# A change to a kernel

A Trainium2 kernel in raw Bass. Each change is traced through the code before it is run; then its result is given, and at the end why.

## The inputs

From the reference program:

~~~python
kernel_name = 'mk_decoder_preln_d1_seqx_r4_095a4c'
~~~

The reference program's inputs, by name, type and shape:

~~~text
x: float32 [4, 1024, 256]
ctx_1024: float32 [4, 77, 256]
L0_attn_qkv_w: float32 [768, 256]
L0_attn_qkv_b: float32 [768]
L0_attn_out_w: float32 [256, 256]
L0_attn_out_b: float32 [256]
L0_xattn_Wq: float32 [256, 256]
L0_xattn_bq: float32 [256]
L0_xattn_Wk: float32 [256, 256]
L0_xattn_bk: float32 [256]
L0_xattn_Wv: float32 [256, 256]
L0_xattn_bv: float32 [256]
L0_xattn_Wo: float32 [256, 256]
L0_xattn_bo: float32 [256]
L0_ffn_W_router: float32 [256, 8]
L0_ffn_b_router: float32 [8]
L0_ffn_W1: float32 [8, 256, 1024]
L0_ffn_b1: float32 [8, 1024]
L0_ffn_W2: float32 [8, 1024, 256]
L0_ffn_b2: float32 [8, 256]
~~~

## The kernel

This version passes the check below. Parts that the changes do not touch are left out, as marked.

~~~python
from collections import Counter
from contextlib import ExitStack
import numpy as np
import concourse.bass as bass
from concourse import mybir
F32 = mybir.dt.float32
F32R = mybir.dt.float32r
F16 = mybir.dt.float16
I32 = mybir.dt.int32
ALU = mybir.AluOpType
ACT = mybir.ActivationFunctionType
AX = mybir.AxisListType
P = 128
NB, S, D = 4, 1024, 256
NH, DH = 16, 16
CTX = 77
NE, FF = 8, 1024
TOPK = 2
EPS = 1e-5
NT = S // P
DC = D // P
FC = FF // P
BANK = 512
NCH = S // BANK
HG = 4
NG = NH // HG
LAST = NB * NG - 1
HROWS = 64
TOK = NB * S
NTT = TOK // P
NBLK = (TOK * TOPK) // P + NE - 1
REGION = TOK + P
NIDLE = NE - 1
NROW = NE * REGION + NIDLE * P
VW = DH + 1
CT = 32
TOKEN, CODE, SECOND, MORE = range(D, D + 4)
SENT = D + 4
NSUB = S // (2 * P)
MAX_ROW = 2 * NSUB
NSET = 3
NSCORE, NSIDE = 3, 3
NPROB = 6
PLACES = 5 * NCH * NT
MAXIMA_END = PLACES - 8
NX, NY = 4, 2
DVE_PART = 3 * FC // 4
WHOLE, FORE, AFT = (0, NT), (0, NT // 2), (NT // 2, NT)
EMPTIED = {"max": "maxed", "max_turn": "nrow", "turn": "turned", "proj": "low", "vproj": "values",
# ... lines 50 to 53 left out
    def __init__(self):
        self.steps = []
        self.ring = []
        self.place = {}
        self.free = {}
        self.number = {}
        self.counts = Counter()
    def add(self, *step):
        self.counts[step[0]] += 1
        self.number[step] = self.counts[step[0]]
        self.steps.append(step)
        if step[0] in EMPTIED:
            self.place[step] = len(self.ring)
            self.ring.append(step)
    def upto(self, *step):
        return self.number[step]
    def bank(self, *step):
        return NSCORE + self.place[step] % NSIDE
    def emptier(self, *step):
        at = self.place[step] - NSIDE
        return (EMPTIED[self.ring[at][0]], *self.ring[at][1:]) if at >= 0 else None
def pause(steps):
    for _ in range(steps):
        yield
def plan():
    p = Plan()
    add = p.add
    users = [None, None]
    def layer_norm(which, b, tiles):
        for tt in range(*tiles):
            add("stats", which, b, tt)
            yield
        add("aggr", which, b, tiles)
        add("rstd", which, b, tiles)
        yield from pause(2)
        add("shift", which, b, tiles)
        for tt in range(*tiles):
            add("norm", which, b, tt)
            yield
    def turn(which, b, tiles):
        for c in range(DC):
            for four in range(tiles[0] // 4, tiles[1] // 4):
                if c == 0 and users[four]:
                    p.free["turned", which, b, c, four] = users[four]
                add("turn", which, b, c, four)
                add("turned", which, b, c, four)
                yield
        yield
    def prepare(b):
        yield from layer_norm("pre", b, WHOLE)
        if b:
            add("fetch", b - 1, "sum")
        yield from turn("pre", b, WHOLE)
        while b and now["unit"] < spread_unit.get(NG * b - 1, NB * S) + 20:
            yield
        if b == 0:
            add("scale_q")
        for mo in range(DC):
            for a in range(2):
                for ch in range(NCH):
                    for kind in ("proj", "high", "low"):
                        add(kind, b, mo, a, ch)
                    if a == 1 and ch == NCH - 1:
                        split.add((b, mo))
                        spread_when_ready()
                    yield
        for two in range(NT // 2):
            add("vproj", b, two)
            add("values", b, two)
            yield
        users[:] = [("vproj", b, NT // 2 - 1)] * NCH
# ... lines 125 to 131 left out
        for which in range(2):
# ... lines 133 to 155 left out
        yield from turn("on", b, tiles)
# ... lines 157 to 204 left out
        add("rows", b, tiles)
# ... lines 206 to 213 left out
    def background():
        for b in range(NB):
            if b:
                yield from complete(b - 1, WHOLE)
            if b + 1 < NB:
                yield from prepare(b + 1)
            if b == NB - 1:
                while ("on", LAST, 0) not in p.number:
                    yield
                yield from complete(b, FORE)
            while now["ended"] < NG * (b + 1):
                yield
    def spread_when_ready():
        while now["spread"] < NB * NG:
            G = now["spread"]
            if (G >= NSET and now["ended"] <= G - NSET) or (G // NG, G % NG * HG // 8) not in split:
                return
            add("spread", G)
            spread_unit[G] = now["unit"]
            now["spread"] += 1
    def row_maxima(G):
        for hh in range(HG):
            for qt in range(NT):
                for kc in range(NCH):
                    add("max", G, hh, qt, kc)
                    add("maxed", G, hh, qt, kc)
                    yield
        add("nmax", G)
        add("max_turn", G)
        add("nrow", G)
        add("max_rows", G)
        yield
    def finish(G, ch):
        add("av", G, ch)
        yield
        add("av_turn", G, ch)
        yield
        add("on", G, ch)
    def step_on(parts):
        if parts and next(parts[0], "end") == "end":
            parts.pop(0)
    now = {"unit": 0, "ended": 0, "spread": 0}
    split, spread_unit = set(), {}
    opening = prepare(0)
    for _ in range(NT + 3):
# ... lines 259 to 261 left out
    for _ in opening:
        pass
    back = context_products()
    next(back)
    add("late_in")
    for i, _ in enumerate(row_maxima(0)):
        if i % 2:
            next(back, None)
    later = background()
    add("route_setup")
    def behind():
        if next(back, "end") == "end":
            next(later, None)
    closing = []
    for G in range(NB * NG):
        maxima = row_maxima(G + 1) if G < LAST else iter(())
        places = [0, 0]
        def between(where):
            places[0] += 1
            if places[0] * (HG * NT * NCH) > places[1] * MAXIMA_END:
                places[1] += 1
                next(maxima, None)
            step_on(closing)
            if where in (1, 2, 3):
                behind()
        def unit(ch, kt, hh):
            add("score", G, ch, kt, hh)
            now["unit"] += 1
        waiting, mine = [], []
        for ch in range(NCH):
            for kt in range(NT):
                unit(ch, kt, 0)
# ... lines 294 to 312 left out
                add("exp", G, ch, kt, 3)
                waiting.append((ch, kt))
                between(2)
                step_on(mine)
        add("attend", G, *waiting.pop(0))
        now["ended"] += 1
        closing = mine + [finish(G, NCH - 1)]
        for _ in maxima:
            pass
        spread_when_ready()
        if G < LAST:
            add("prefetch", G)
    for part in closing:
        for _ in part:
# ... lines 327 to 329 left out
    while parts:
        parts = [part for part in parts if next(part, "end") != "end"]
    return p
PREFETCH = {LAST - 3: [("w1", n) for n in range(5)], LAST - 2: [("w1", n) for n in range(5, 8)],
            LAST - 1: [("w2", n) for n in range(3)],
            LAST: [("w2", n) for n in range(3, 8)] + [("b1", None), ("b2", None)]}
NWEIGHTS = sum(len(parts) for parts in PREFETCH.values())
def build(nc, t):
    p = plan()
    with ExitStack() as ctx:
        names = ["x0_in0", "x0_in1", "x0_in2", "x0_in3", "x_in", "proj_in", "special_in", "special_out", "late_in",
                 "context_in", "max_rows", "stored", "scattered", "idle_zeroed", "weights_in", "added",
                 "first_set", "filled", "k_zeros", "chain", "specials_rounded", "slopes_done", "zeroed", "route_in",
                 "zero_at", "blocks_known", "xi_turned", "xiT_made", "act_w1", "dve_w1", "w2_high", "w2_low_dve",
                 "w2_low_pool", "up_fore", "up_aft", "hid_fore", "hid_aft", "hid_high", "hid_low", "down", "yo_made"]
        names += [f"spread{i}_{pair}" for i in range(NSET) for pair in range(HG // 2)]
        names += [f"slots_in{i}" for i in range(NX)]
        names = sorted({*names, *p.counts})
        sem = {n: ctx.enter_context(nc.semaphore(n)) for n in names}
        ps = ctx.enter_context(nc.psum_tensor("ps", [P, 8, BANK], F32))
        dram = lambda name, shape: nc.dram_tensor(name, shape, F32, kind="Internal").ap()
# ... lines 351 to 353 left out
        sb = lambda name, shape, dt=F32: ctx.enter_context(nc.sbuf_tensor(name, shape, dt))
        ident = sb("ident", [P, P])
# ... lines 356 to 361 left out
        with ExitStack() as stack:
            sb = lambda name, shape, dt=F32: stack.enter_context(nc.sbuf_tensor(name, shape, dt))
# ... lines 364 to 367 left out
            vt[0] = sb("values0", [P, NT, NH * VW + CT - VW])
            qa, ka = [None] * NSET, [None] * NSET
            for i in (1, 2, 0):
                qa[i] = sb(f"stacked_q{i}", [P, HG // 2, S], F32R)
                ka[i] = sb(f"stacked_k{i}", [P, HG, S], F32R)
            prob = sb("prob", [P, NPROB, BANK])
            vt[1] = sb("values1", [P, NT, NH * VW + CT - VW])
            xr = sb("xr", [P, NT, D])
            xn = sb("xn", [P, NT, SENT])
            xT = sb("xT", [P, DC, S])
            on = sb("on", [P, NT, D])
            av = sb("av", [P, BANK])
            sc = sb("sc", [P, NT, CTX])
            pT = sb("pT", [CTX, BANK])
            wo, xwo = sb("wo", [P, DC, D]), sb("xwo", [P, DC, D])
            bqk = sb("bqk", [P, 2, DC])
            bv_all, bo_all, xbo_all = (sb(n, [P, D]) for n in ("bv_all", "bo_all", "xbo_all"))
            wr, br_all = sb("wr", [P, DC, NE]), sb("br_all", [P, NE])
            slopes = sb("slopes", [P, NH, P], F16)
            ramps = sb("ramps", [P, 2, P], F16)
            ones_row = sb("ones_row", [1, P])
            minus_half = sb("minus_half", [P, NT])
            ctx_keys = sb("ctx_keys", [P, NB, DC, CTX])
            ctx_vals = sb("ctx_vals", [CTX, NB, D])
            ctx_bias = sb("ctx_bias", [1, NB, CTX])
            stats, mv = sb("stats_of", [P, NT, 6]), sb("mv", [P, NT, 2])
            varp, rstd, shift = sb("varp", [P, NT]), sb("rstd_of", [P, NT]), sb("shift_of", [P, NT])
            rden = sb("rden", [P, 4 * HG])
            rmax, nmax = sb("rmax", [P, HG * NT, NCH]), sb("nmax_of", [P, HG * NT])
            nrow = sb("nrow_of", [HG * NT, P], F32R)
            smax, ssum = sb("smax", [P, NT]), sb("ssum", [P, NT])
            earlier, every = sb("earlier", [P, P]), sb("every", [P, P])
# ... lines 400 to 408 left out
        with ExitStack() as stack:
            sb = lambda name, shape, dt=F32: stack.enter_context(nc.sbuf_tensor(name, shape, dt))
            w1 = sb("w1", [P, NE, DC, FF])
            w2 = sb("w2", [P, NE, FC, D])
            b1 = sb("b1", [P, NE, FC])
# ... lines 414 to 429 left out
        kround = qa[2][:, 0:2, :]
        qraw = on[0:DH, 0:4, :].rearrange("p a n -> p (a n)")
        qround = qa[1][0:DH, 0, :]
        ramp_in = on[:, 4, :].rearrange("p (a n) -> p a n", a=2)
        slope_in = sc[:, 0, 0:NH]
        NC = NB * CTX
        cw = [xn[:, 2 * i:2 * i + 2, 0:D] for i in range(3)]
        cx = xr[:, 0:NB, :]
# ... lines 438 to 444 left out
        ended, row = (idle[:, used + i * NBLK:used + (i + 1) * NBLK] for i in range(2))
# ... lines 446 to 448 left out
        unit_of = lambda G, ch, kt, hh: ((G * NCH + ch) * NT + kt) * HG + hh
        n_scatters = lambda b: 16 * TOPK * NT * (b + 1)
        last_of = lambda tiles: tiles[1] - 1
        block = ctx.enter_context(nc.Block())
        @block.sync
        def _(e):
            for i in range(NT // 2):
                e.dma_start(xr[:, 2 * i:2 * i + 2, :], x_rows(0)[:, 2 * i:2 * i + 2, :]).then_inc(sem[f"x0_in{i}"], 16)
            e.dma_start(ident[:, :], t["c_ident"]).then_inc(sem["proj_in"], 16)
            e.dma_start(wqkv[:, :, :], t["wqkv"].rearrange("(c p) n -> p c n", p=P)).then_inc(sem["proj_in"], 16)
            e.dma_start(bqk[:, :, :], t["bqk"]).then_inc(sem["proj_in"], 16)
            e.dma_start(bv_all[:, :], t["bv"].broadcast_to([P, D])).then_inc(sem["proj_in"], 16)
            for kind, *k in p.steps:
                if kind == "specials":
                    e.dma_start(kraw, t["c_kspec"].rearrange("(a p) n -> p a n", p=P)).then_inc(sem["special_in"], 16)
                    e.dma_start(qraw, t["c_qspec"]).then_inc(sem["special_in"], 16)
                    e.dma_start(ramp_in, t["c_ramps"].rearrange("a p n -> p a n")).then_inc(sem["special_in"], 16)
                    e.dma_start(slope_in, t["c_slopes"].broadcast_to([P, NH])).then_inc(sem["special_in"], 16)
                    e.wait_ge(sem["specials_rounded"], 2)
                    e.dma_start(kspec_dram.rearrange("(a p) n -> p a n", p=P), kround.bitcast(F32)).then_inc(sem["special_out"], 16)
                    e.dma_start(qspec_dram, qround.bitcast(F32)).then_inc(sem["special_out"], 16)
                elif kind == "late_in":
                    e.dma_start(wo[:, :, :], t["wo"].rearrange("(c p) n -> p c n", p=P)).then_inc(sem["late_in"], 16)
                    e.dma_start(bo_all[:, :], t["bo"].broadcast_to([P, D])).then_inc(sem["late_in"], 16)
                    e.dma_start(xbo_all[:, :], t["xbo"].broadcast_to([P, D])).then_inc(sem["late_in"], 16)
                    e.dma_start(wr[:, :, :], t["wr"].rearrange("(c p) n -> p c n", p=P)).then_inc(sem["late_in"], 16)
                    e.dma_start(br_all[:, :], t["br"].broadcast_to([P, NE])).then_inc(sem["late_in"], 16)
                    e.dma_start(earlier[:, :], t["c_low"]).then_inc(sem["late_in"], 16)
                    e.dma_start(steps[:, :], t["c_first"]).then_inc(sem["late_in"], 16)
                elif kind == "route_setup":
                    e.wait_ge(sem["zeroed"], 1)
                    for n in range(NIDLE):
                        e.dma_start(rows_in[NE * REGION + n * P:NE * REGION + (n + 1) * P, :], no_rows[:, :]).then_inc(sem["idle_zeroed"], 16)
                    e.dma_start(t["out"][TOK:TOK + P, :], no_rows[:, 0:D]).then_inc(sem["idle_zeroed"], 16)
                elif kind == "spread":
                    G, = k
                    b, g, i = G // NG, G % NG, G % NSET
                    mo = g * HG // 8
                    e.wait_ge(sem["high"], p.upto("high", b, mo, 1, NCH - 1))
                    e.wait_ge(sem["low"], p.upto("low", b, mo, 1, NCH - 1))
                    if G >= NSET:
                        e.wait_ge(sem["attend"], attend_of(G - NSET, NCH - 1, NT - 1))
                    if G == 0:
                        e.wait_ge(sem["k_zeros"], 2 * NSET)
                        e.wait_ge(sem["special_out"], 32)
                        e.wait_ge(sem["slopes_done"], 1)
                    for hh in range(HG):
                        h = g * HG + hh
# ... lines 497 to 501 left out
                        for j in range(4):
                            rows = slice(base + DH * j, base + DH * (j + 1))
                            e.dma_start(qa[i][rows, hh // 2, :].bitcast(F32), q_rows[j]).then_inc(sem[f"spread{i}_{hh // 2}"], 16)
                            e.dma_start(ka[i][rows, hh, :].bitcast(F32), k_rows[j]).then_inc(sem[f"spread{i}_{hh // 2}"], 16)
                elif kind == "max_rows":
                    G, = k
                    e.wait_ge(sem["nrow"], G + 1)
# ... lines 509 to 516 left out
                elif kind == "prefetch" and k[0] in PREFETCH:
                    G, = k
# ... lines 519 to 524 left out
                            e.dma_start(w1[:, n, :, :], t["w1"][n].rearrange("(c p) f -> p c f", p=P)).then_inc(sem["weights_in"], 16)
                        elif name == "w2":
                            e.dma_start(w2[:, n, :, :], t["w2"][n].rearrange("(c p) f -> p c f", p=P)).then_inc(sem["weights_in"], 16)
                        elif name == "b1":
                            e.dma_start(b1[:, :, :], t["b1"]).then_inc(sem["weights_in"], 16)
                        else:
                            e.dma_start(b2_all[:, :, :].rearrange("p n f -> p (n f)"), t["b2"].broadcast_to([P, NE * D])).then_inc(sem["weights_in"], 16)
# ... lines 532 to 537 left out
            e.wait_ge(sem["idle_zeroed"], 16 * (NIDLE + 1 + NE))
            e.wait_ge(sem["attend"], attend_of(LAST, NCH - 1, NT - 1))
            e.wait_ge(sem["stored"], 16 * (NB + 1))
            for n in range(NBLK):
                if n >= NX:
                    e.wait_ge(sem["added"], 16 * (n - NX + 1))
                at = e.value_load(row_of[0:1, n:n + 1], min_val=0, max_val=NROW - P)
                e.dma_start(xi[n % NX][:, :], rows_in[bass.ds(at, P), :]).then_inc(sem[f"slots_in{n % NX}"], 16)
        @block.tensor
        def _(e):
            def side_bank(*step):
                before = p.emptier(*step)
                if before:
                    e.wait_ge(sem[before[0]], p.upto(*before))
                return p.bank(*step)
            for kind, *k in p.steps:
                if kind == "score":
                    G, ch, kt, hh = k
                    b, g, i, u = G // NG, G % NG, G % NSET, unit_of(*k)
# ... lines 557 to 560 left out
                    if u >= NSCORE:
                        e.wait_ge(sem["exp"], u - NSCORE + 1)
                    bank = u % NSCORE
                    m = e.matmul(ps[:, bank, :], ka[i][:, hh, kt * P:(kt + 1) * P],
                                 qa[i][:, hh // 2, ch * BANK:(ch + 1) * BANK], start=True, stop=True)
                    if kt // 4 == ch:
                        m = e.matmul(ps[:, bank, (kt % 4) * P:(kt % 4 + 1) * P], slopes[:, g * HG + hh, :], ramps[:, kt % 2, :],
                                     start=False, stop=True, skip_group_check=True)
                    m.then_inc(sem["score"], 1)
                elif kind == "attend":
                    G, ch, kt = k
                    b, g = G // NG, G % NG
                    if kt == 0 and G > 0:
                        e.wait_ge(sem["on"], p.upto("on", G - 1, ch))
                    e.wait_ge(sem["exp"], unit_of(G, ch, kt, HG - 1) + 1)
                    for hh in range(HG):
                        c0 = (g * HG + hh) * VW
# ... lines 578 to 586 left out
                elif kind == "max":
                    G, hh, qt, kc = k
                    g, i = G % NG, G % NSET
                    if (qt, kc) == (0, 0) and hh % 2 == 0:
                        e.wait_ge(sem[f"spread{i}_{hh // 2}"], spread_in(G))
                    if G == 0 and (hh, qt, kc) == (0, 0, 0):
                        e.wait_ge(sem["slopes_done"], 1)
                    bank = side_bank(kind, *k)
                    m = e.matmul(ps[:, bank, :], qa[i][:, hh // 2, qt * P:(qt + 1) * P],
                                 ka[i][:, hh, kc * BANK:(kc + 1) * BANK], start=True, stop=True)
                    if qt // 4 == kc:
                        m = e.matmul(ps[:, bank, (qt % 4) * P:(qt % 4 + 1) * P], slopes[:, g * HG + hh, :], ramps[:, 1 - qt % 2, :],
                                     start=False, stop=True, skip_group_check=True)
                    m.then_inc(sem["max"], 1)
                elif kind == "max_turn":
                    G, = k
                    e.wait_ge(sem["nmax"], G + 1)
                    bank = side_bank(kind, *k)
                    e.transpose(ps[0:HG * NT, bank, 0:P], nmax[:, :], ident[:, :]).then_inc(sem["max_turn"], 1)
                elif kind == "turn":
                    which, b, c, four = k
                    if which == "pre" and b == 0 and c == 0 and four == 0:
                        e.wait_ge(sem["proj_in"], 64)
                    if c == 0 and which == "on":
                        e.wait_ge(sem["on"], p.upto("on", NG * b + NG - 1, four))
                    elif c == 0:
                        e.wait_ge(sem["norm"], p.upto("norm", which, b, 4 * four + 3))
# ... lines 614 to 732 left out
            def turn_block(n):
                e.wait_ge(sem[f"slots_in{n % NX}"], 16 * (n // NX + 1))
                if n:
                    e.wait_ge(sem["xiT_made"], n)
                for c in range(DC):
                    m = e.transpose(ps[:, 0, c * P:(c + 1) * P], xi[n % NX][:, c * P:(c + 1) * P], ident[:, :])
                m.then_inc(sem["xi_turned"], 1)
# ... lines 740 to 753 left out
            def down(n):
                bank = 5 + n % 2
                e.wait_ge(sem["w2_low_dve"], n + 1)
                e.wait_ge(sem["w2_low_pool"], n + 1)
                e.wait_ge(sem["hid_low"], n + 1)
                if n >= 2:
                    e.wait_ge(sem["yo_made"], n - 1)
                products = ((hid_high, w2_high[n % 2]), (hid_high, w2_low), (hid_low, w2_high[n % 2]))
                for c in range(FC):
                    for i, (h, w) in enumerate(products):
                        m = e.matmul(ps[:, bank, 0:D], h[:, c, :], w[:, c, :], start=(c == 0 and i == 0), stop=(c == FC - 1 and i == 2))
                m.then_inc(sem["down"], 1)
# ... lines 766 to 837 left out
            def copy_block(n):
                e.wait_ge(sem["xi_turned"], n + 1)
                if n >= 2:
                    e.wait_ge(sem["up_aft"], n - 1)
                e.activation(xiT[n % 2][:, :, :].rearrange("p c n -> p (c n)"), ps[:, 0, 0:D], ACT.Copy).then_inc(sem["xiT_made"], 1)
            def pick_weights(n):
                expert[n] = e.value_load(expert_of[0:1, n:n + 1], min_val=0, max_val=NE - 1)
                if n >= 2:
                    e.wait_ge(sem["up_aft"], n - 1)
                e.activation(w1_now[n % 2][:, 0, :], w1[:, bass.ds(expert[n], 1), 0, :].rearrange("p a f -> p (a f)"), ACT.Copy).then_inc(sem["act_w1"], 1)
            def split_weights(n):
                if n >= 2:
                    e.wait_ge(sem["down"], n - 1)
                e.activation(w2_high[n % 2][:, :, :], w2[:, bass.ds(expert[n], 1), :, :].rearrange("p a c f -> p (a c) f"), ACT.Copy).then_inc(sem["w2_high"], 1)
            def hidden(n):
                e.wait_ge(sem["up_fore"], n + 1)
                if n >= 2:
                    e.wait_ge(sem["hid_low"], n - 1)
                for q in range(FC // 2):
                    m = e.activation(hidT[n % 2][:, q, :], ps[:, 1 + 2 * (n % 2), q * P:(q + 1) * P], ACT.Relu,
                                     bias=b1[:, bass.ds(expert[n], 1), q])
                m.then_inc(sem["hid_fore"], 1)
            def split_hidden(n):
                e.wait_ge(sem["hid_aft"], n + 1)
                e.wait_ge(sem["hid_fore"], n + 1)
                if n >= 1:
                    e.wait_ge(sem["down"], n)
                e.activation(hid_high[:, :, :], hidT[n % 2][:, :, :], ACT.Copy).then_inc(sem["hid_high"], 1)
# ... lines 866 to 885 left out
        def _(e):
            links = [0]
            def then(ins):
                links[0] += 1
                ins.then_inc(sem["chain"], 1)
                e.wait_ge(sem["chain"], links[0])
            e.memset(minus_half[:, :], -0.5)
            e.memset(ones_row[:, :], 1.0).then_inc(sem["first_set"], 1)
            for kind, *k in p.steps:
                if kind == "maxed":
                    G, hh, qt, kc = k
                    e.wait_ge(sem["max"], p.upto("max", *k))
                    e.tensor_reduce(rmax[:, hh * NT + qt, kc:kc + 1], ps[:, p.bank("max", *k), :], AX.X, ALU.max).then_inc(sem["maxed"], 1)
                elif kind == "nmax":
                    G, = k
                    e.wait_ge(sem["maxed"], HG * NT * NCH * (G + 1))
                    e.tensor_reduce(nmax[:, :], rmax[:, :, :], AX.X, ALU.max).then_inc(sem["nmax"], 1)
                elif kind == "nrow":
                    G, = k
                    e.wait_ge(sem["max_turn"], G + 1)
                    if G:
                        e.wait_ge(sem["max_rows"], 64 * G)
                    e.tensor_scalar(nrow[:, :], ps[0:HG * NT, p.bank("max_turn", G), 0:P], -1.0, None, ALU.mult).then_inc(sem["nrow"], 1)
                elif kind == "on":
                    G, ch = k
                    b, g = G // NG, G % NG
                    e.wait_ge(sem["av_turn"], p.upto("av_turn", G, ch))
                    if g == 0 and b:
                        e.wait_ge(sem["turn"], p.upto("turn", "on", b - 1, DC - 1, NCH - 1))
                    if G == LAST:
                        e.wait_ge(sem["on"], p.upto("on", G, ch) - 1)
                    heads = ps[:, 6 + ch, :].rearrange("p (n c) -> p n c", c=CT)
                    then(e.reciprocal(rden[:, :], heads[:, :, DH]))
# ... lines 919 to 921 left out
                        rden[:, :].rearrange("p (t h) -> p t h", h=HG).unsqueeze(3).broadcast_to([P, 4, HG, DH]), ALU.mult).then_inc(sem["on"], 1)
# ... lines 923 to 934 left out
                elif kind == "aggr":
# ... lines 936 to 939 left out
                    then(m)
                    e.tensor_scalar(varp[:, part_of(tiles)], mv[:, part_of(tiles), 1], EPS, None, ALU.add).then_inc(sem["aggr"], 1)
                elif kind == "shift":
                    which, b, tiles = k
                    part = part_of(tiles)
                    e.wait_ge(sem["rstd"], p.upto("rstd", *k))
                    e.scalar_tensor_tensor(out=shift[:, part], in0=mv[:, part, 0], scalar=-1.0, in1=rstd[:, part],
                                           op0=ALU.mult, op1=ALU.mult).then_inc(sem["shift"], 1)
                elif kind == "fill":
                    e.memset(vt[0][:, :, :], 1.0)
                    e.memset(vt[1][:, :, :], 1.0).then_inc(sem["filled"], 1)
                elif kind == "specials":
                    e.wait_ge(sem["special_in"], 64)
                    e.wait_ge(sem["proj_in"], 64)
                    e.tensor_copy(kround, kraw).then_inc(sem["specials_rounded"], 1)
                    e.tensor_copy(qround, qraw).then_inc(sem["specials_rounded"], 1)
                    e.tensor_copy(ramps[:, :, :], ramp_in)
                    for h in range(NH):
                        m = e.tensor_scalar(slopes[:, h, :], ident[:, :], slope_in[:, h:h + 1], None, ALU.mult)
                    m.then_inc(sem["slopes_done"], 1)
                elif kind == "scale_q":
                    e.wait_ge(sem["proj_in"], 64)
# ... lines 962 to 964 left out
                elif kind == "low":
                    b, mo, a, ch = k
                    cols = slice(ch * BANK, (ch + 1) * BANK)
                    if (mo, a, ch) == (0, 0, 0) and b:
                        for G in range(NG * (b - 1), NG * b):
                            for pair in range(HG // 2):
                                e.wait_ge(sem[f"spread{G % NSET}_{pair}"], spread_in(G))
                    e.wait_ge(sem["high"], p.upto("high", *k))
                    e.scalar_tensor_tensor(out=lo[a][:, mo, cols], in0=ps[:, p.bank("proj", *k), :], scalar=bqk[:, a, mo:mo + 1],
# ... lines 974 to 979 left out
                            e.wait_ge(sem["filled"], 1)
# ... lines 981 to 1042 left out
                    e.tensor_scalar(no_rows[:, TOKEN:TOKEN + 1].bitcast(I32), steps[:, P - 1:P], float(TOK), None, ALU.add).then_inc(sem["zeroed"], 1)
# ... lines 1044 to 1052 left out
                    def pick(which, src):
                        then(e.tensor_reduce(top[which][:, part], src[:, part, :], AX.X, ALU.max))
                        then(e.tensor_tensor(tmp[:, part, :], src[:, part, :], bc(top[which][:, part]), ALU.is_equal))
                        then(e.tensor_tensor(tmp[:, part, :], tmp[:, part, :], be(pick_order[:, :]), ALU.mult))
                        then(e.tensor_reduce(first[:, part], tmp[:, part, :], AX.X, ALU.max))
                        then(e.tensor_tensor(chosen[which][:, part, :], bc(first[:, part]), be(pick_order[:, :]), ALU.is_equal))
# ... lines 1059 to 1097 left out
                        e.tensor_tensor(xn[:, part, MORE], top[0][:, part], top[1][:, part], ALU.subtract).then_inc(sem["rows"], 1)
# ... lines 1099 to 1119 left out
            def pick_weights(n):
                expert[n] = e.value_load(expert_of[0:1, n:n + 1], min_val=0, max_val=NE - 1)
                if n >= 2:
                    e.wait_ge(sem["up_aft"], n - 1)
                e.tensor_copy(w1_now[n % 2][:, 1, :], w1[:, bass.ds(expert[n], 1), 1, :].rearrange("p a f -> p (a f)")).then_inc(sem["dve_w1"], 1)
            def split_weights(n):
                e.wait_ge(sem["w2_high"], n + 1)
                if n >= 1:
                    e.wait_ge(sem["down"], n)
                part = slice(0, DVE_PART)
                e.tensor_tensor(w2_low[:, part, :], w2[:, bass.ds(expert[n], 1), part, :].rearrange("p a c f -> p (a c) f"),
                                w2_high[n % 2][:, part, :].bitcast(F32), ALU.subtract).then_inc(sem["w2_low_dve"], 1)
            def hidden(n):
                e.wait_ge(sem["up_aft"], n + 1)
                if n >= 2:
                    e.wait_ge(sem["hid_low"], n - 1)
                for q in range(FC // 2):
                    f = FC // 2 + q
                    m = e.tensor_scalar(hidT[n % 2][:, f, :], ps[:, 2 + 2 * (n % 2), q * P:(q + 1) * P],
                                        b1[:, bass.ds(expert[n], 1), f], 0.0, ALU.add, ALU.max)
                m.then_inc(sem["hid_aft"], 1)
            def split_hidden(n):
                e.wait_ge(sem["hid_high"], n + 1)
                if n >= 1:
                    e.wait_ge(sem["down"], n)
                e.tensor_tensor(hid_low[:, :, :], hidT[n % 2][:, :, :], hid_high[:, :, :].bitcast(F32), ALU.subtract).then_inc(sem["hid_low"], 1)
            def weigh_block(n):
                y, w, bw, x = yo[n % NY], weight[n % NY], bias[n % NY], xi[n % NX]
                e.wait_ge(sem[f"slots_in{n % NX}"], 16 * (n // NX + 1))
                if n >= NY:
                    e.wait_ge(sem["added"], 16 * (n - NY + 1))
                then(e.scalar_tensor_tensor(out=w[:, :], in0=x[:, CODE:CODE + 1], scalar=code_of[:, n:n + 1], in1=x[:, MORE:MORE + 1],
                                            op0=ALU.is_equal, op1=ALU.mult))
                then(e.tensor_tensor(w[:, :], w[:, :], x[:, SECOND:SECOND + 1], ALU.add))
                then(e.tensor_scalar(bw[:, :], b2_all[:, bass.ds(expert[n], 1), :].rearrange("p a f -> p (a f)"), w[:, :], None, ALU.mult))
                e.wait_ge(sem["down"], n + 1)
                e.scalar_tensor_tensor(out=y[:, :], in0=ps[:, 5 + n % 2, 0:D], scalar=w[:, :], in1=bw[:, :],
                                       op0=ALU.mult, op1=ALU.add).then_inc(sem["yo_made"], 1)
# ... lines 1158 to 1176 left out
        def _(e):
            for kind, *k in p.steps:
                if kind == "rstd":
                    which, b, tiles = k
                    part = part_of(tiles)
                    if which == "pre" and b == 0:
                        e.wait_ge(sem["first_set"], 1)
                    e.wait_ge(sem["aggr"], p.upto("aggr", *k))
                    e.tensor_tensor(rstd[:, part], varp[:, part], minus_half[:, part], ALU.pow).then_inc(sem["rstd"], 1)
                elif kind == "fill":
                    made = 0
                    for i in range(NSET):
                        for half in range(2):
                            r = HROWS * half
                            if made:
                                e.wait_ge(sem["k_zeros"], made)
                            made += 1
                            e.memset(ka[i][r:r + HROWS, 1 - half:HG:2, :].bitcast(F32), 0.0).then_inc(sem["k_zeros"], 1)
                elif kind == "fetch":
                    b, use = k
                    if (b, use) == (1, "norm"):
# ... lines 1198 to 1205 left out
                elif kind == "context_in":
                    e.wait_ge(sem["slopes_done"], 1)
                    e.wait_ge(sem["special_out"], 32)
                    e.wait_ge(sem["vproj"], NT // 2)
# ... lines 1210 to 1229 left out
                        e.wait_ge(sem["rows"], p.upto("rows", b, tiles))
# ... lines 1231 to 1239 left out
            def split_weights(n):
                e.wait_ge(sem["w2_high"], n + 1)
                if n >= 1:
                    e.wait_ge(sem["down"], n)
                part = slice(DVE_PART, FC)
                e.tensor_tensor(w2_low[:, part, :], w2[:, bass.ds(expert[n], 1), part, :].rearrange("p a c f -> p (a c) f"),
                                w2_high[n % 2][:, part, :].bitcast(F32), ALU.subtract).then_inc(sem["w2_low_pool"], 1)
# ... lines 1247 to 1260 left out
def constants():
    slopes = 0.5 ** np.arange(NH)
# ... lines 1263 to 1272 left out
    kspec[:, MAX_ROW, :] = 1.0
    p, f = np.arange(P)[:, None], np.arange(P)[None, :]
    ramps = np.stack([-2.0 * np.maximum(0, p - f), -2.0 * np.maximum(0, f - p)]) / 16.0
    first = np.tile(np.arange(P, dtype=np.float32)[None, :] * P, (P, 1))
    first[:, P - 1] = np.arange(P)
    return {
        "c_ident": np.eye(P, dtype=np.float32),
        "c_kspec": kspec.reshape(NH * DH, S),
        "c_slopes": (16.0 * slopes).astype(np.float32)[None, :],
        "c_ramps": ramps.astype(np.float32),
        "c_qspec": qspec,
        "c_low": (np.arange(P)[:, None] < np.arange(P)[None, :]).astype(np.float32),
        "c_first": first,
    }
def kernel(**inputs):
# ... lines 1288 to 1307 left out
    t = {k: nc.dram_tensor("in_" + k, v.shape, mybir.dt.from_np(v.dtype), kind="ExternalInput").ap()
         for k, v in arrays.items()}
    t["out"] = nc.dram_tensor("out", [TOK + P, D], F32, kind="ExternalOutput").ap()
# ... lines 1311 to 1314 left out
~~~

## The check

Each version is built for the chip and then run in the instruction-level simulator with its race detector on. The run must end, and the outputs must be finite and agree with the reference within bounds. A version can fail by a data race, a semaphore race, a deadlock, NaN or inf, wrong values, a read of memory that it has not written, or a refusal by the build. The simulator fills memory that was never written with NaN and refuses most reads of bytes that still belong to an earlier tile. The race detector takes semaphore waits and drains, with what follows from them, as order. Queue order serves between TensorE's matmuls and transposes, except in the row-tile case below; on another engine it does not order a compute instruction's write after an earlier compute instruction's read, whatever the distance. It also counts as data races, when nothing orders them, two engines on one PSUM bank and 32-partition quadrant, reads included; two matmuls from different row tiles of one tiling mode into one bank and quadrant; and two Pool instructions in which different Q7 cores both read or both write the same 16 partitions, the cores being counted from each operand's start partition. A wait on an engine's compute instruction covers its earlier compute instructions. Most reads of SBUF or PSUM bytes last written under another tensor's name are refused, padding included.

## Change 1, to the kernel above

~~~diff
--- before.py
+++ after.py
@@ -41,8 +41,8 @@
 NSET = 3
 NSCORE, NSIDE = 3, 3
 NPROB = 6
-PLACES = 5 * NCH * NT
-MAXIMA_END = PLACES - 8
+UNITS = HG * NCH * NT
+LEAD = 12
 NX, NY = 4, 2
 DVE_PART = 3 * FC // 4
 WHOLE, FORE, AFT = (0, NT), (0, NT // 2), (NT // 2, NT)
@@ -232,17 +232,29 @@
             spread_unit[G] = now["unit"]
             now["spread"] += 1
     def row_maxima(G):
-        for hh in range(HG):
+        for pair in range(HG // 2):
             for qt in range(NT):
                 for kc in range(NCH):
-                    add("max", G, hh, qt, kc)
-                    add("maxed", G, hh, qt, kc)
-                    yield
+                    for odd in (1, 0):
+                        add("max", G, 2 * pair + odd, qt, kc)
+                        add("maxed", G, 2 * pair + odd, qt, kc)
+                        now["maxima"] += 1
+                        yield
+    def row_place(G):
+        yield
         add("nmax", G)
+        yield
+        yield
         add("max_turn", G)
+        yield
         add("nrow", G)
         add("max_rows", G)
-        yield
+    def all_maxima():
+        for G in range(1, NB * NG):
+            while now["spread"] <= G:
+                yield
+            yield from row_maxima(G)
+            placing.append(row_place(G))
     def finish(G, ch):
         add("av", G, ch)
         yield
@@ -252,7 +264,8 @@
     def step_on(parts):
         if parts and next(parts[0], "end") == "end":
             parts.pop(0)
-    now = {"unit": 0, "ended": 0, "spread": 0}
+    now = {"unit": 0, "ended": 0, "spread": 0, "maxima": 0}
+    placing = []
     split, spread_unit = set(), {}
     opening = prepare(0)
     for _ in range(NT + 3):
@@ -267,6 +280,11 @@
     for i, _ in enumerate(row_maxima(0)):
         if i % 2:
             next(back, None)
+    placing.append(row_place(0))
+    while placing:
+        step_on(placing)
+        next(back, None)
+    maxima = all_maxima()
     later = background()
     add("route_setup")
     def behind():
@@ -274,19 +292,18 @@
             next(later, None)
     closing = []
     for G in range(NB * NG):
-        maxima = row_maxima(G + 1) if G < LAST else iter(())
-        places = [0, 0]
         def between(where):
-            places[0] += 1
-            if places[0] * (HG * NT * NCH) > places[1] * MAXIMA_END:
-                places[1] += 1
-                next(maxima, None)
             step_on(closing)
             if where in (1, 2, 3):
                 behind()
         def unit(ch, kt, hh):
             add("score", G, ch, kt, hh)
             now["unit"] += 1
+            late = now["unit"] + UNITS + LEAD - now["maxima"]
+            fits = now["maxima"] % 2 == hh % 2
+            for _ in range(((1 if late < 3 else 3) if fits else 2) if late > 0 else 0):
+                next(maxima, None)
+            step_on(placing)
         waiting, mine = [], []
         for ch in range(NCH):
             for kt in range(NT):
@@ -317,8 +334,6 @@
         add("attend", G, *waiting.pop(0))
         now["ended"] += 1
         closing = mine + [finish(G, NCH - 1)]
-        for _ in maxima:
-            pass
         spread_when_ready()
         if G < LAST:
             add("prefetch", G)
@@ -330,16 +345,16 @@
     while parts:
         parts = [part for part in parts if next(part, "end") != "end"]
     return p
-PREFETCH = {LAST - 3: [("w1", n) for n in range(5)], LAST - 2: [("w1", n) for n in range(5, 8)],
-            LAST - 1: [("w2", n) for n in range(3)],
-            LAST: [("w2", n) for n in range(3, 8)] + [("b1", None), ("b2", None)]}
+PREFETCH = {LAST - 3: [("w1", n) for n in range(5)], LAST - 2: [("w1", n) for n in range(5, 7)],
+            LAST - 1: [("w1", 7)] + [("w2", n) for n in range(4)],
+            LAST: [("w2", n) for n in range(4, 8)] + [("b1", None), ("b2", None)]}
 NWEIGHTS = sum(len(parts) for parts in PREFETCH.values())
 def build(nc, t):
     p = plan()
     with ExitStack() as ctx:
         names = ["x0_in0", "x0_in1", "x0_in2", "x0_in3", "x_in", "proj_in", "special_in", "special_out", "late_in",
                  "context_in", "max_rows", "stored", "scattered", "idle_zeroed", "weights_in", "added",
-                 "first_set", "filled", "k_zeros", "chain", "specials_rounded", "slopes_done", "zeroed", "route_in",
+                 "first_set", "filled", "chain", "specials_rounded", "slopes_done", "zeroed", "route_in",
                  "zero_at", "blocks_known", "xi_turned", "xiT_made", "act_w1", "dve_w1", "w2_high", "w2_low_dve",
                  "w2_low_pool", "up_fore", "up_aft", "hid_fore", "hid_aft", "hid_high", "hid_low", "down", "yo_made"]
         names += [f"spread{i}_{pair}" for i in range(NSET) for pair in range(HG // 2)]
@@ -368,8 +383,10 @@
             vt[0] = sb("values0", [P, NT, NH * VW + CT - VW])
             qa, ka = [None] * NSET, [None] * NSET
             for i in (1, 2, 0):
+                if i == 0:
+                    sb("later_weights", [P, 6, S])
                 qa[i] = sb(f"stacked_q{i}", [P, HG // 2, S], F32R)
-                ka[i] = sb(f"stacked_k{i}", [P, HG, S], F32R)
+                ka[i] = sb(f"stacked_k{i}", [P, HG // 2, S], F32R)
             prob = sb("prob", [P, NPROB, BANK])
             vt[1] = sb("values1", [P, NT, NH * VW + CT - VW])
             xr = sb("xr", [P, NT, D])
@@ -383,8 +400,8 @@
             bqk = sb("bqk", [P, 2, DC])
             bv_all, bo_all, xbo_all = (sb(n, [P, D]) for n in ("bv_all", "bo_all", "xbo_all"))
             wr, br_all = sb("wr", [P, DC, NE]), sb("br_all", [P, NE])
-            slopes = sb("slopes", [P, NH, P], F16)
-            ramps = sb("ramps", [P, 2, P], F16)
+            slopes = sb("slopes", [P, NH // 2, 2, P], F16)
+            ramps = sb("ramps", [P, 2, 2, P], F16)
             ones_row = sb("ones_row", [1, P])
             minus_half = sb("minus_half", [P, NT])
             ctx_keys = sb("ctx_keys", [P, NB, DC, CTX])
@@ -430,8 +447,9 @@
         kround = qa[2][:, 0:2, :]
         qraw = on[0:DH, 0:4, :].rearrange("p a n -> p (a n)")
         qround = qa[1][0:DH, 0, :]
-        ramp_in = on[:, 4, :].rearrange("p (a n) -> p a n", a=2)
-        slope_in = sc[:, 0, 0:NH]
+        ramp_in = on[:, 4:6, :].rearrange("p t d -> p (t d)")
+        halves_in = on[:, 6, :].rearrange("p (a n) -> p a n", a=2)
+        slope_in = sc[:, 0, 0:NH // 2]
         NC = NB * CTX
         cw = [xn[:, 2 * i:2 * i + 2, 0:D] for i in range(3)]
         cx = xr[:, 0:NB, :]
@@ -449,6 +467,7 @@
         unit_of = lambda G, ch, kt, hh: ((G * NCH + ch) * NT + kt) * HG + hh
         n_scatters = lambda b: 16 * TOPK * NT * (b + 1)
         last_of = lambda tiles: tiles[1] - 1
+        rows_of = lambda h: slice(HROWS * (h % 2), HROWS * (h % 2) + HROWS)
         block = ctx.enter_context(nc.Block())
         @block.sync
         def _(e):
@@ -462,8 +481,9 @@
                 if kind == "specials":
                     e.dma_start(kraw, t["c_kspec"].rearrange("(a p) n -> p a n", p=P)).then_inc(sem["special_in"], 16)
                     e.dma_start(qraw, t["c_qspec"]).then_inc(sem["special_in"], 16)
-                    e.dma_start(ramp_in, t["c_ramps"].rearrange("a p n -> p a n")).then_inc(sem["special_in"], 16)
-                    e.dma_start(slope_in, t["c_slopes"].broadcast_to([P, NH])).then_inc(sem["special_in"], 16)
+                    e.dma_start(ramp_in, t["c_ramps"]).then_inc(sem["special_in"], 16)
+                    e.dma_start(slope_in, t["c_slopes"]).then_inc(sem["special_in"], 16)
+                    e.dma_start(halves_in, t["c_halves"].rearrange("p (a n) -> p a n", a=2)).then_inc(sem["special_in"], 16)
                     e.wait_ge(sem["specials_rounded"], 2)
                     e.dma_start(kspec_dram.rearrange("(a p) n -> p a n", p=P), kround.bitcast(F32)).then_inc(sem["special_out"], 16)
                     e.dma_start(qspec_dram, qround.bitcast(F32)).then_inc(sem["special_out"], 16)
@@ -489,7 +509,6 @@
                     if G >= NSET:
                         e.wait_ge(sem["attend"], attend_of(G - NSET, NCH - 1, NT - 1))
                     if G == 0:
-                        e.wait_ge(sem["k_zeros"], 2 * NSET)
                         e.wait_ge(sem["special_out"], 32)
                         e.wait_ge(sem["slopes_done"], 1)
                     for hh in range(HG):
@@ -502,7 +521,7 @@
                         for j in range(4):
                             rows = slice(base + DH * j, base + DH * (j + 1))
                             e.dma_start(qa[i][rows, hh // 2, :].bitcast(F32), q_rows[j]).then_inc(sem[f"spread{i}_{hh // 2}"], 16)
-                            e.dma_start(ka[i][rows, hh, :].bitcast(F32), k_rows[j]).then_inc(sem[f"spread{i}_{hh // 2}"], 16)
+                            e.dma_start(ka[i][rows, hh // 2, :].bitcast(F32), k_rows[j]).then_inc(sem[f"spread{i}_{hh // 2}"], 16)
                 elif kind == "max_rows":
                     G, = k
                     e.wait_ge(sem["nrow"], G + 1)
@@ -550,6 +569,13 @@
                 if before:
                     e.wait_ge(sem[before[0]], p.upto(*before))
                 return p.bank(*step)
+            def ramp(bank, tile, h, above):
+                for half in range(2):
+                    f0, f1 = ((0, HROWS), (0, P))[half] if not above else ((0, P), (HROWS, P))[half]
+                    at = (tile % 4) * P
+                    m = e.matmul(ps[:, bank, at + f0:at + f1], slopes[rows_of(h), h // 2, half, :], ramps[rows_of(h), above, half, f0:f1],
+                                 start=False, stop=True, skip_group_check=True)
+                return m
             for kind, *k in p.steps:
                 if kind == "score":
                     G, ch, kt, hh = k
@@ -561,11 +587,11 @@
                     if u >= NSCORE:
                         e.wait_ge(sem["exp"], u - NSCORE + 1)
                     bank = u % NSCORE
-                    m = e.matmul(ps[:, bank, :], ka[i][:, hh, kt * P:(kt + 1) * P],
-                                 qa[i][:, hh // 2, ch * BANK:(ch + 1) * BANK], start=True, stop=True)
+                    rows = rows_of(hh)
+                    m = e.matmul(ps[:, bank, :], ka[i][rows, hh // 2, kt * P:(kt + 1) * P],
+                                 qa[i][rows, hh // 2, ch * BANK:(ch + 1) * BANK], start=True, stop=True)
                     if kt // 4 == ch:
-                        m = e.matmul(ps[:, bank, (kt % 4) * P:(kt % 4 + 1) * P], slopes[:, g * HG + hh, :], ramps[:, kt % 2, :],
-                                     start=False, stop=True, skip_group_check=True)
+                        m = ramp(bank, kt, g * HG + hh, kt % 2)
                     m.then_inc(sem["score"], 1)
                 elif kind == "attend":
                     G, ch, kt = k
@@ -587,16 +613,16 @@
                 elif kind == "max":
                     G, hh, qt, kc = k
                     g, i = G % NG, G % NSET
-                    if (qt, kc) == (0, 0) and hh % 2 == 0:
+                    if (qt, kc) == (0, 0) and hh % 2 == 1:
                         e.wait_ge(sem[f"spread{i}_{hh // 2}"], spread_in(G))
-                    if G == 0 and (hh, qt, kc) == (0, 0, 0):
+                    if G == 0 and (hh, qt, kc) == (1, 0, 0):
                         e.wait_ge(sem["slopes_done"], 1)
                     bank = side_bank(kind, *k)
-                    m = e.matmul(ps[:, bank, :], qa[i][:, hh // 2, qt * P:(qt + 1) * P],
-                                 ka[i][:, hh, kc * BANK:(kc + 1) * BANK], start=True, stop=True)
+                    rows = rows_of(hh)
+                    m = e.matmul(ps[:, bank, :], qa[i][rows, hh // 2, qt * P:(qt + 1) * P],
+                                 ka[i][rows, hh // 2, kc * BANK:(kc + 1) * BANK], start=True, stop=True)
                     if qt // 4 == kc:
-                        m = e.matmul(ps[:, bank, (qt % 4) * P:(qt % 4 + 1) * P], slopes[:, g * HG + hh, :], ramps[:, 1 - qt % 2, :],
-                                     start=False, stop=True, skip_group_check=True)
+                        m = ramp(bank, qt, g * HG + hh, 1 - qt % 2)
                     m.then_inc(sem["max"], 1)
                 elif kind == "max_turn":
                     G, = k
@@ -949,13 +975,13 @@
                     e.memset(vt[0][:, :, :], 1.0)
                     e.memset(vt[1][:, :, :], 1.0).then_inc(sem["filled"], 1)
                 elif kind == "specials":
-                    e.wait_ge(sem["special_in"], 64)
+                    e.wait_ge(sem["special_in"], 80)
                     e.wait_ge(sem["proj_in"], 64)
                     e.tensor_copy(kround, kraw).then_inc(sem["specials_rounded"], 1)
                     e.tensor_copy(qround, qraw).then_inc(sem["specials_rounded"], 1)
-                    e.tensor_copy(ramps[:, :, :], ramp_in)
-                    for h in range(NH):
-                        m = e.tensor_scalar(slopes[:, h, :], ident[:, :], slope_in[:, h:h + 1], None, ALU.mult)
+                    e.tensor_copy(ramps[:, :, :, :].rearrange("p a b n -> p (a b n)"), ramp_in)
+                    for j in range(NH // 2):
+                        m = e.tensor_scalar(slopes[:, j, :, :], halves_in, slope_in[:, j:j + 1], None, ALU.mult)
                     m.then_inc(sem["slopes_done"], 1)
                 elif kind == "scale_q":
                     e.wait_ge(sem["proj_in"], 64)
@@ -1183,15 +1209,6 @@
                         e.wait_ge(sem["first_set"], 1)
                     e.wait_ge(sem["aggr"], p.upto("aggr", *k))
                     e.tensor_tensor(rstd[:, part], varp[:, part], minus_half[:, part], ALU.pow).then_inc(sem["rstd"], 1)
-                elif kind == "fill":
-                    made = 0
-                    for i in range(NSET):
-                        for half in range(2):
-                            r = HROWS * half
-                            if made:
-                                e.wait_ge(sem["k_zeros"], made)
-                            made += 1
-                            e.memset(ka[i][r:r + HROWS, 1 - half:HG:2, :].bitcast(F32), 0.0).then_inc(sem["k_zeros"], 1)
                 elif kind == "fetch":
                     b, use = k
                     if (b, use) == (1, "norm"):
@@ -1273,13 +1290,15 @@
     kspec[:, MAX_ROW, :] = 1.0
     p, f = np.arange(P)[:, None], np.arange(P)[None, :]
     ramps = np.stack([-2.0 * np.maximum(0, p - f), -2.0 * np.maximum(0, f - p)]) / 16.0
+    halves = [np.tile(np.arange(HROWS) + HROWS * half, 2) for half in range(2)]
     first = np.tile(np.arange(P, dtype=np.float32)[None, :] * P, (P, 1))
     first[:, P - 1] = np.arange(P)
     return {
         "c_ident": np.eye(P, dtype=np.float32),
         "c_kspec": kspec.reshape(NH * DH, S),
-        "c_slopes": (16.0 * slopes).astype(np.float32)[None, :],
-        "c_ramps": ramps.astype(np.float32),
+        "c_slopes": np.repeat(16.0 * slopes.reshape(NH // 2, 2).T, HROWS, axis=0).astype(np.float32),
+        "c_ramps": np.stack([ramps[:, rows, :] for rows in halves], axis=1).transpose(2, 0, 1, 3).reshape(P, 4 * P).astype(np.float32),
+        "c_halves": np.concatenate([np.eye(P)[rows] for rows in halves], axis=1).astype(np.float32),
         "c_qspec": qspec,
         "c_low": (np.arange(P)[:, None] < np.arange(P)[None, :]).astype(np.float32),
         "c_first": first,
~~~

### Trace

1. Diff in order.
 - Plan constants: `PLACES`, `MAXIMA_END` go; `UNITS = 64`, `LEAD = 12` come.
 - `row_maxima`: heads go in the order 1,0 then 3,2; the `nmax`, `max_turn`, `nrow`, `max_rows` steps move to `row_place`, stepped separately through `placing`. `all_maxima` runs groups 1 to 15 back to back. `unit` paces it.
 - `PREFETCH` moves w1/w2 parts between groups; the count stays 18.
 - `k_zeros` and the Pool memsets go.
 - `ka` halves to `[P, HG//2, S]`; `later_weights` pads before set 0.
 - `slopes`, `ramps` get new shapes; `ramp_in`, `halves_in`, `slope_in` are views of `on` and `sc`; there are five special loads (wait 80).
 - `ramp()` and the score and max matmuls contract over 64 rows, with `rows_of`.
 - Constants: `c_slopes`, `c_ramps`, `c_halves`.

2. Pacing by hand. `row_maxima(0)` leaves `maxima` = 64. `placing` is then drained, so `nmax(0)`, `max_turn(0)`, `nrow(0)` all come before any maximum of group 1. Unit 1 (hh 0): late = 1+76-64 = 13, parity fits, 3 steps, 67. Unit 2: late 11, 67 odd, hh 1, 3 steps, 70. Units 3 to 6 give 73, 76, 79, 82. Unit 7: late 1, one step, 83. From there one step a unit: maxima = unit + 76. Each unit then steps `placing` once.

3. End of group 1: maxima reaches 128 after unit 52. Unit 53 calls `next(maxima)`; the generator leaves `row_maxima(1)`, runs `placing.append(row_place(1))`, and goes on in the same call to G = 2. Does `while now["spread"] <= G` hold it? `spread_when_ready` lets G = 0, 1, 2 through with no ended group, once (0,0) and (0,1) are in `split`. Both are added in `prepare(0)`, exhausted by `for _ in opening`. So spread is 3, above 2, and nothing holds it. Unit 53 adds `max(2,1,0,0)` and `maxed(2,1,0,0)`; then `step_on(placing)` meets only the first bare `yield`.

4. Unit 54 adds `max(2,0,0,0)` and `maxed(2,0,0,0)`, then `placing` resumes and adds `nmax(1)`. Two reductions of group 2 therefore stand on VectorE ahead of `nmax(1)`. Unit 55 adds `maxed(2,1,0,1)`, unit 56 another; `max_turn(1)` comes only at unit 57.

5. Is `rmax` doubled for that overlap? `rmax = sb("rmax", [P, HG * NT, NCH])` is unchanged, and the writer is `e.tensor_reduce(rmax[:, hh * NT + qt, kc:kc + 1], ...)` with no group index. `maxed(2,1,0,0)` replaces row 8 column 0 and `maxed(2,0,0,0)` row 0 column 0, both group 1 values, before `nmax(1)` reads all 32 rows.

6. Does a semaphore order these against the read? `nmax` waits `sem["maxed"] >= 64 * 2 = 128`. The two early reductions are increments 129 and 130, so the wait does not cover them. The Trainium skill's VectorE page says the pipeline flush does not make a same-engine read after write safe; here `then` is not used either. The pair is unordered.

7. The other direction: `maxed(2,1,0,1)` writes row 8 column 1 after `nmax(1)` read it. It waits only for its own `max`. The matmul waits for `side_bank`'s emptier, three places back in the ring; with only maxima on the ring around it, that is a `maxed` issued before `nmax(1)`. The `score` waits are on `exp`, which does not depend on `nmax(1)` either. No path leads from the `nmax(1)` read to this write, and queue order on VectorE does not order a write after an earlier read. In the earlier plan the next group's maxima followed `max_turn` on TensorE, which waits `sem["nmax"]`; that link is what the move loses. A background step on the ring could order this one write, but not the pair of step 6.

8. Row tiles: score u uses bank u % 3, and u-3 sits on the opposite half of the rows. Before writing there is `wait_ge(sem["exp"], u - NSCORE + 1)`, and that exp follows the matmul, so the bank is handed over across row tiles by semaphore. Side banks do the same through `emptier`. `ramp` uses `rows_of(h)` with h = 4g+hh, the same parity as the main matmul, so both stay on one row tile and queue order serves.

9. Ramp values: above = 0 is nonzero where f < p; half 0 has p up to 63, so columns 0:64 suffice, and half 1 takes all 128. Above = 1 is nonzero where f > p; half 0 takes all, half 1 takes 64:128. `halves_in` picks row p = 64·half + local row, so the product lands on output partition p. The two halves contract separately and add. This holds.

10. Zero fill removed: the matmul now reads only 64 rows, and `spread` writes four blocks of 16 rows in each half of `qa` and `ka`. The unread half needs no zeros. The first max of a pair is the odd head, and the spread wait moved to `hh % 2 == 1`; `slopes_done` moved to (1,0,0). Both stand before the first read.

11. Special loads: five DMAs give 80, matching the wait. `ramp_in` is 512 columns over two `on` rows, `halves_in` 256 over one, `slope_in` 8. Outputs are fp16 in SBUF, which is legal on VectorE.

12. Space: `ka` saves 3 × 8 KiB = 24 KiB, `later_weights` costs 6 × 1024 × 4 = 24 KiB, `slopes` stays 4096 bytes, `ramps` grows 512 bytes. Growth is small. The waits before the moved prefetches are left out, so nothing is judged there.

13. Weighing: the fault in `rmax` occurs on the plan's own fixed order, first around unit 53 of group 0, and repeats for later groups. The wrong maximum is only a softmax shift, so the values might stay finite and even close; that effect is weaker evidence than the missing order. The forecast is an unordered access to `rmax` between `maxed` of the next group and `nmax`, reported as a data race.

Verdict before the run: it fails with a data race (chance of passing: 6 in 100).

### Result

The version failed with a data race.

~~~text
RaceCondition: Single-core race (core 0)
READ(rmax) without proper synchronization with prior op WRITE(rmax) which is DVE instruction #223, but this READ is only synchronized with DVE instructions through #222.
Prior Instruction I-22565 : DVE TensorReduce wait:S[max]>=129 out=[dt.float32@rmax_set+16:[[64, 128], [1, 1]]] in=[dt.float32@ps_set+1536:[[4096, 128], [1, 512]]] op=AluOpType.max axis=AxisListType.X  update:S[maxed]++1
Current Instruction I-22569 : DVE TensorReduce wait:S[maxed]>=128 out=[dt.float32@nmax_of_set:[[32, 128], [1, 32]]] in=[dt.float32@rmax_set:[[64, 128], [2, 32], [1, 2]]] op=AluOpType.max axis=AxisListType.X  update:S[nmax]++1
~~~

## Trying a fix

Steps 4 to 6 found it. I-22565 is `maxed(2, 1, 0, 0)`, DVE #223, increment 129; I-22569 is `nmax(1)`, whose 128 covers only through #222. `row_place` caused it. A repair that keeps the single `rmax` buffer needs both orders: `nmax` before the next group's reductions, and those reductions ordered after its read (step 7).

~~~diff
--- before.py
+++ after.py
@@ -241,7 +241,7 @@
                         now["maxima"] += 1
                         yield
+        add("nmax", G)
     def row_place(G):
         yield
-        add("nmax", G)
         yield
         yield
@@ -921,4 +921,6 @@
                 if kind == "maxed":
                     G, hh, qt, kc = k
+                    if G and (hh, qt, kc) == (1, 0, 0):
+                        e.wait_ge(sem["nmax"], G)
                     e.wait_ge(sem["max"], p.upto("max", *k))
                     e.tensor_reduce(rmax[:, hh * NT + qt, kc:kc + 1], ps[:, p.bank("max", *k), :], AX.X, ALU.max).then_inc(sem["maxed"], 1)
~~~

Each `nmax` now follows its 64 reductions, and the next group's first reduction waits for it, so both directions on `rmax` are ordered. That wait cannot deadlock, because `nmax` stands earlier in the VectorE stream. No memory is added, and the ring order is unchanged. What remains is what the race hid: a ring step between `max_turn` and `nrow` that waits on `nrow`, or the moved prefetches, whose waits are left out. Passing is likelier than not. Chance of passing: 72 in 100.

The patched version passed the check.

The run confirms that both hunks together remove the race, and that no deadlock or prefetch fault was hidden behind it; the patched version was not run on a chip. The patch cures the fault. It puts `nmax` back ahead of the next group's reductions, leaves `max_turn` and `nrow` in `row_place`, and keeps the single `rmax` buffer. Indexing `rmax` by `G % 2` is another place to mend. Neither hunk was tested alone. By the code, moving `nmax` only puts its read ahead of the reported write; the new wait is what orders that write after the read. The new wait without that move would deadlock, because `maxed(2, 1, 0, 0)` would wait on VectorE for an `nmax(1)` that stands behind it.

## Why change 1 failed

The deciding rule comes from the message and the stated check: a read needs a wait, a drain or what follows from them to order it after the earlier write, and the count in `nmax(G)` covers the reductions of groups up to G alone. Before the change, `add("nmax", G)` directly followed the last `maxed` of its group in the same generator, and the next group's maxima came after it.

On a chip, queue order alone already mixes group 2's value into group 1's maxima. Stale reading is less sure: the VectorE page says one intervening DVE op removed it, and one `maxed` stands between. Whether the output would suffer is not run; the shift may cancel in the softmax.

The trace in hindsight. The forecast was right, by the real cause; steps 3, 5 and 6 decided it. Step 4 is false in "`max_turn(1)` comes only at unit 57": unit 53 reaches the first `yield`, 54 adds `nmax(1)`, 55 reaches the third `yield`, 56 adds `max_turn(1)`. Step 10's "four blocks of 16 rows in each half" rests on the left-out lines that set `base`. Step 7's reverse hazard, a later write after the `nmax(1)` read, is not shown by the message; the patched version orders it with the wait on `nmax`. The values of the failing version were not shown by a result.

To carry over. When a plan lets the next group's writes start before the closing reduction of the current one, check that the buffer is indexed by group and each reuse is ordered after the last read, or that those writes come after the reduction and are ordered after its read, by a wait of their own, an explicit drain or through another engine. Check also that every earlier write to the bytes the reduction reads is ordered before it. A fixed count such as `HG * NT * NCH * (G + 1)` covers only the groups up to G.
